# A change to a kernel

A Trainium2 kernel in raw Bass. Each change is traced through the code before it is run; then its result is given, and at the end why.

## The inputs

From the reference program:

~~~python
kernel_name = 'mk_adaln_ffn_d2_seqx_r4_790d44'
~~~

The reference program's inputs, by name, type and shape:

~~~text
x: float32 [4, 512, 512]
fside_BxSxS_0: float32 [4, 512, 512]
cond_512: float32 [4, 128]
L0_cond_w: float32 [512]
L0_cond_u: float32 [512]
L0_ffn_router_scale: float32 [512]
L0_ffn_gate_w: float32 [512, 8]
L0_ffn_gate_up: float32 [8, 512, 1024]
L0_ffn_down: float32 [8, 512, 512]
L0_ffn_per_expert_scale: float32 [8]
L1_cond_w: float32 [512]
L1_cond_u: float32 [512]
L1_ffn_Wg: float32 [512, 8]
L1_ffn_w1: float32 [8, 512, 2048]
L1_ffn_w2: float32 [8, 2048, 512]
~~~

## The kernel

This version passes the check below. Parts that the changes do not touch are left out, as marked.

~~~python
from contextlib import ExitStack, nullcontext
import numpy as np
import concourse.bass as bass
from concourse import mybir
F32 = mybir.dt.float32
F32R = mybir.dt.float32r
BF16 = mybir.dt.bfloat16
I32 = mybir.dt.int32
U32 = mybir.dt.uint32
ALU = mybir.AluOpType
ACT = mybir.ActivationFunctionType
AX = mybir.AxisListType
P = 128
B, T, D = 4, 512, 512
S = B * T
NT = S // P
KD = D // P
TB = T // P
E = 8
NQ = B * KD
F0 = 512
F1 = 2048
CAP = 640
NG = 40
# ... lines 25 to 37 stand in the diff
LATE = 8
F_LATE = 4 * NGRP - LATE
# ... lines 40 to 46 stand in the diff
CLIP = 30.0
assert NG * P == ROWS and 2 * S // P + E - 1 <= NGD
ROUTE_A, ROUTE_B = NT // 2 + 3, NT // 2 + 5
AHEAD = 4
PAIR = 2 * P
ROUTE = ((0, 0, NT), (1, 0, NT // 2), (1, NT // 2, NT))
def static_wait(eng, sem, value):
    if isinstance(value, int) and value <= 0:
        return
    eng.wait_ge(sem, value)
def adaln_moe_kernel(nc, x, x_t, fs_t, params, rowpar, gu, dn, wc, out):
    ctx = ExitStack()
    with ctx:
        def sb(name, shape, dt):
            return ctx.enter_context(nc.sbuf_tensor(name, shape, dt))
        def sem(name):
            return ctx.enter_context(nc.semaphore(name))
        hbuf = [nc.dram_tensor(f"hbuf{l}", (HROWS, DW), F32, kind="Internal").ap() for l in range(2)]
        ek_d = nc.dram_tensor("ek_d", (NQ, P, T), F32, kind="Internal").ap()
        ekv_d = nc.dram_tensor("ekv_d", (NQ, P, T), F32, kind="Internal").ap()
        eu_d = nc.dram_tensor("eu_d", (NQ, P, T), F32, kind="Internal").ap()
        ratio_d = nc.dram_tensor("ratio_d", (NQ, P, TB, P), F32, kind="Internal").ap()
        ident = sb("ident", [P, P], F32)
        tri = sb("tri", [P, P], BF16)
        ones = sb("ones", [P, P], BF16)
        iota_e = sb("iota_e", [P, E], F32)
        iota_m = sb("iota_m", [P, NT], F32)
        iota_t = sb("iota_t", [P, NTAB], F32)
        one8 = sb("one8", [P, E], F32)
        iota_c = sb("iota_c", [P, P], BF16)
        part_i = sb("part_i", [P, 1], I32)
        part = sb("part", [P, 1], F32)
        padrow = sb("padrow", [P, 1], F32)
        jrel = sb("jrel", [P, KJ], F32)
        sloti = sb("sloti", [P, 2, NT], I32)
        hif = sb("hif", [P, 2, NT], F32)
        lof = sb("lof", [P, 2, NT], F32)
# ... lines 84 to 89 stand in the diff
        rowp = sb("rowp", [P, B * P + E], F32)
        w_col = [par[:, 0:KD], par[:, 2 * KD:3 * KD]]
        u_col = [par[:, KD:2 * KD], par[:, 3 * KD:4 * KD]]
        rs_col = par[:, 4 * KD:5 * KD]
        gate = [par[:, 5 * KD + l * KD * E:5 * KD + (l + 1) * KD * E].rearrange("p (k e) -> p k e", k=KD)
                for l in range(2)]
        gate0s = sb("gate0s", [P, KD, E], F32)
        tsum = sb("tsum", [P, B], F32)
        tf = sb("tf", [P, B], F32)
        half = sb("half", [P, B], F32)
        gsc = sb("gsc", [P, B], F32)
        ew = sb("ew", [P, 2, KD], F32)
        dcy = sb("dcy", [P, 2, KD], F32)
        ssq = sb("ssq", [P, NT], F32)
        rms = sb("rms", [P, NT], F32)
# ... lines 105 to 124 left out
        eidi = sb("eidi", [P, NTAB], I32)
        chgi = sb("chgi", [P, NTAB], I32)
        vali = sb("vali", [P, NTAB], I32)
        moref = sb("moref", [P, 3, E + 1], F32)
        more = sb("more", [P, 3, E + 1], I32)
        slotf = sb("slotf", [P, 2, NT], F32)
        over = sb("over", [P, 2, NT], F32)
# ... lines 132 to 139 left out
        h_rows = at(0, "h_rows", [P, NT, D], F32)
        sgT = at(32, "sgT", [P, NQ, T], F32)
        zero = at(64, "zero", [P, DW], F32)
        iota_i = at(66.25, "iota_i", [P, P], I32)
# ... lines 144 to 153 left out
        sqj = at(a_at + 8, "sqj", [P, D], F32)
        dec0 = at(a_at + 10, "dec0", [P, B, KD], F32)
        wgu = at(0, "wgu", [P, 4, KD, 2 * F0], F32R)
        wdn = at(64, "wdn", [P, 4, KD, D], F32R)
        HK = KD // 2
        HALVES = (slice(0, HK), slice(HK, KD))
        def place_of(w, n):
            return w[:, bass.ds(n, 1), :, :].rearrange("p o k f -> p (o k) f")
        wplace = cmp_m[:, :, :].rearrange("p e j -> p (e j)")[:, 0:NTAB].bitcast(I32)
# ... lines 163 to 169 left out
        yb = [at(d_at + 120 + 2 * i, f"yb{i}", [P, D], F32) for i in range(2)]
        rgu = [at(d_at + 124 + 16 * i, f"rgu{i}", [P, KD, 2 * F0], F32) for i in range(2)]
        rdn = [at(d_at + 156 + 8 * i, f"rdn{i}", [P, KD, D], F32) for i in range(2)]
# ... lines 173 to 175 left out
        xin = [at(64 + 2 * i, f"xin{i}", [P, D], F32) for i in range(8)]
        rin = [at(d_at + (172 if i < 8 else 108) + 2 * i, f"rin{i}", [P, D], F32) for i in range(NT)]
        def tables(kb, l):
            return (at(kb, f"ohlo{l}", [P, 2, NT, P], BF16), at(kb + 8, f"ohhi{l}", [P, 2, NT, NG], BF16),
                    at(kb + 10.5, f"idxv{l}", [P, 2, NT, 2, NG], BF16))
        ohlo, ohhi, idxv = zip(tables(d_at + 140, 0), tables(32, 1))
        XTh = at(64, "XTh", [P, 2, KD, CAP], F32R)
        XTl = at(84, "XTl", [P, 2, KD, CAP], F32R)
        hth = [at(kb, f"hth{i}", [P, W4 + WB], F32R) for i, kb in enumerate((112, 115, 20, 23, 32, 35, 38, 41))]
        htl = [at(kb, f"htl{i}", [P, W4 + WB], F32R) for i, kb in enumerate((118, 121, 26, 29, 44, 47, 50, 53))]
        xg = [at(2.0625 * i, f"xg{i}", [P, DW], F32) for i in range(NTX)]
        yo = [at(128 + 2 * i, f"yo{i}", [P, D], F32) for i in range(5)]
# ... lines 188 to 192 left out
        def w1c(w, p):
# ... lines 194 to 197 left out
        def w2_place(c):
            return c % 2 if c < NCH - 2 else 2 + c % 2
        bank = [ctx.enter_context(nc.psum_tensor(f"bank{i}", [P, 512], F32)) for i in range(8)]
# ... lines 201 to 209 left out
        IDXB = [bank[6][:, 128:128 + 2 * NG], bank[0][:, 0:2 * NG]]
# ... lines 211 to 222 left out
        s_zout = sem("zero_filled")
# ... lines 224 to 227 left out
        s_idxp, s_idx = sem("slot_tokens_summed"), sem("slot_tokens")
        s_cw, s_cws = sem("token_weights"), [sem(f"token_weights_stored{l}") for l in range(2)]
        s_const = sem("pool_constants")
# ... lines 231 to 273 left out
        f_xg = [sem(f"F_rows_in{i}") for i in range(NTX)]
        f_w = [sem(f"F_weights_in{i}") for i in range(2)]
        f_wh1, f_wl1 = sem("F_w1_hi"), sem("F_w1_lo")
# ... lines 277 to 281 left out
        f_yo = sem("F_y_added")
# ... lines 283 to 290 left out
        def _(sp):
# ... lines 292 to 311 left out
            def store_h(b):
                sp.wait_ge(s_h, (b + 1) * KD)
                sp.dma_start(hbuf[0][b * T:(b + 1) * T, 0:D].rearrange("(j p) d -> p j d", p=P),
                             h_rows[:, b * TB:(b + 1) * TB, :]).then_inc(s_hs[0], 16)
            load_k(0)
            load_k(1)
            load_x(0)
            load_k(2)
            load_x(1)
            load_k(3)
            for q in range(NQ):
                b, ct = divmod(q, KD)
                store_e(q)
                if q + 4 < NQ:
                    load_k(q + 4)
                if q < 2:
                    load_x(q + 2)
                if q == 2:
                    sp.wait_ge(s_zero, 1)
# ... lines 331 to 336 stand in the diff
                        store_h(b - 1)
            store_h(B - 1)
            def store_cw(l):
                sp.wait_ge(s_cw, l + 1)
                sp.dma_start(hbuf[l][0:S, D:DW].rearrange("(j p) e -> p j e", p=P), prob[:, :, :])\
                  .then_inc(s_cws[l], 16)
            stage_ended(sp, end_c[0])
            half_cols = (slice(0, HK * 2 * F0), slice(HK * 2 * F0, KD * 2 * F0))
            for h in range(2):
                sp.dma_start(rgu[0][:, HALVES[h], :].rearrange("p k f -> p (k f)"), gu[0][:, half_cols[h]])\
                  .then_inc(d_rgu[0][h], 16)
            sp.dma_start(rdn[0][:, :, :].rearrange("p k f -> p (k f)"), dn[0]).then_inc(d_rdn[0], 16)
            store_cw(0)
            for p in range(2):
                sp.wait_ge(s_eko[p], 16 * NQ // 2)
# ... lines 352 to 355 left out
            def load_gu(t, p):
                e = sp.value_load(eidi[0:1, bass.ds(t, 1)], min_val=0, max_val=E - 1)
                c = sp.value_load(chgi[0:1, bass.ds(t, 1)], min_val=0, max_val=1)
                static_wait(sp, d_lgu, 2 * t - 2)
                for h in range(2):
                    sp.dma_start(rgu[p][:, HALVES[h], :].rearrange("p k f -> p (k f)"),
                                 gu[bass.ds(e, 1)].rearrange("o p f -> (o p) f")[:, half_cols[h]], cond=c,
                                 bounds_check="skip_entire_dma").then_inc(d_rgu[p][h], 16)
            def load_dn(t, p):
                e = sp.value_load(eidi[0:1, bass.ds(t, 1)], min_val=0, max_val=E - 1)
                c = sp.value_load(chgi[0:1, bass.ds(t, 1)], min_val=0, max_val=1)
                static_wait(sp, d_ldn, t - 1)
                sp.dma_start(rdn[p][:, :, :].rearrange("p k f -> p (k f)"),
                             dn[bass.ds(e, 1)].rearrange("o p f -> (o p) f"), cond=c,
                             bounds_check="skip_entire_dma").then_inc(d_rdn[p], 16)
# ... lines 371 to 418 left out
            for j in range(NT):
                sp.wait_ge(e_h, j + 1)
                sp.dma_start(hbuf[1][j * P:(j + 1) * P, 0:D], h_rows[:, j, :]).then_inc(s_hs[1], 16)
# ... lines 422 to 428 left out
            with sp.Fori(0, NGRP - 2) as G:
                for p in range(2):
                    load_w(2 * G + 2 + p, 2 * G + 2 + p, p)
            for p in range(2):
                sp.wait_ge(f_wl1, C_LATE + p + 1)
                sp.wait_ge(f_wl2v, p + 1)
                sp.dma_start(wrw[p][:, :], wc[NCH - 2 + p]).then_inc(f_w[p], 16)
# ... lines 436 to 438 left out
            sp.wait_ge(f_yo, 16 * NG)
        @block.gpsimd
        def _(pl):
            g = nc.gpsimd
            g.memset(zero[:, :], 0.0).then_inc(s_zero, 1)
            g.memset(ident[:, :], 0.0).then_inc(s_const, 1)
            g.memset(tri[:, :], 1.0).then_inc(s_const, 1)
            g.memset(ones[:, :], 1.0).then_inc(s_const, 1)
            g.memset(one8[:, :], 1.0).then_inc(s_const, 1)
            g.memset(tick[:, :], 0.0).then_inc(s_const, 1)
            g.iota(iota_i[:, :], [[1, P]], base=0, channel_multiplier=0).then_inc(s_const, 1)
            g.iota(part_i[:, :], [[0, 1]], base=0, channel_multiplier=1).then_inc(s_const, 1)
            pl.wait_ge(s_const, 7)
            g.affine_select(out=ident[:, :], in_=ident[:, :], compare_op=ALU.not_equal, fill=1.0, base=0,
                            pattern=[[-1, P]], channel_multiplier=1).then_inc(s_const, 1)
            g.affine_select(out=tri[:, :], in_=tri[:, :], compare_op=ALU.is_gt, fill=0.0, base=0,
                            pattern=[[1, P]], channel_multiplier=-1).then_inc(s_const, 1)
            g.tensor_copy(iota_t[:, :], iota_i[:, 0:NTAB]).then_inc(s_const, 1)
            g.tensor_copy(iota_c[:, :], iota_i[:, :]).then_inc(s_const, 1)
            g.tensor_copy(part[:, :], part_i[:, :]).then_inc(s_const, 1)
            pl.wait_ge(s_const, 12)
            g.tensor_copy(iota_e[:, :], iota_t[:, 0:E]).then_inc(s_const, 1)
            g.tensor_scalar(iota_m[:, :], iota_t[:, 0:NT], float(P), None, ALU.mult).then_inc(s_const, 1)
            g.tensor_scalar(padrow[:, :], part[:, :], float(S), None, ALU.add).then_inc(s_const, 1)
# ... lines 463 to 468 stand in the diff
                p = q % 2
                pl.wait_ge(s_e1, q + 1)
                static_wait(pl, s_db, q - 1)
                static_wait(pl, s_eko[p], 16 * (q // 2))
                g.tensor_scalar(cA["ek"][:, p, :], cA["e1"][:, p, :], E30, None, ALU.min).then_inc(s_ek, 1)
                static_wait(pl, s_nb, q - 1)
                static_wait(pl, s_kvo[p], 16 * (q // 2))
                pl.wait_ge(s_ek, q + 1)
                g.tensor_tensor(cA["ekv"][:, p, :], cA["ek"][:, p, :], cA["kT"][:, q % 4, :], ALU.mult)\
                 .then_inc(s_ekv, 1)
                pl.wait_ge(s_e20, q + 1)
                g.tensor_scalar(cA["e20"][:, q % 4, :], cA["e20"][:, q % 4, :], E30, None, ALU.min).then_inc(s_e2c, 1)
                static_wait(pl, s_np, q - 3)
                pl.wait_ge(s_e2c, q + 1)
                g.tensor_tensor(cA["e2k"][:, q % 4, :], cA["e20"][:, q % 4, :], cA["kT"][:, q % 4, :], ALU.mult)\
                 .then_inc(s_e2k, 1)
            def inverse_check(q):
                pl.wait_ge(s_r0, q + 1)
                static_wait(pl, s_rat, q - 1)
                g.tensor_tensor(cA["t"][:, q % 2, :], cA["dm"][:, q % 2, :], cA["r0"][:, q % 2, :], ALU.mult)\
# ... lines 489 to 494 left out
            def shifted(n, j0, j1):
                js, nj = slice(j0, j1), j1 - j0
# ... lines 497 to 500 left out
            def token_terms(n):
                l, j0, j1 = ROUTE[n]
                js, nj = slice(j0, j1), j1 - j0
                for k in range(2):
                    rel = jrel[:, k * NT + j0:k * NT + j1]
                    pl.wait_ge(s_hi, 2 * n + k + 1)
                    g.tensor_tensor(idxv[l][:, k, js, 0, :], ohhi[l][:, k, js, :],
                                    rel.unsqueeze(2).to_broadcast([P, nj, NG]), ALU.mult)
                    g.tensor_tensor(idxv[l][:, k, js, 1, :], ohhi[l][:, k, js, :],
                                    prel[:, k, js].unsqueeze(2).to_broadcast([P, nj, NG]), ALU.mult).then_inc(s_iv, 1)
            stage_ended(pl, end_c[0])
            pl.wait_ge(s_sq, NT)
            g.tensor_scalar(rstd[:, :], ssq[:, :], 1.0 / D, 1e-6, ALU.mult, ALU.add).then_inc(s_ms, 1)
# ... lines 514 to 516 left out
            g.tensor_tensor(ex9[:, :, :], ex9[:, :, :], rms[:, :].unsqueeze(2).to_broadcast([P, NT, E + 1]), ALU.mult)\
             .then_inc(s_lx, 1)
            pl.wait_ge(s_ex, 3)
            g.tensor_tensor(prob[:, :, :], ex9[:, :, 0:E], rsm[:, :].unsqueeze(2).to_broadcast([P, NT, E]), ALU.mult)\
             .then_inc(s_ex, 1)
            pl.wait_ge(s_ex, 4)
            g.tensor_tensor(prob[:, :, :], prob[:, :, :],
                            rowp[:, B * P:B * P + E].unsqueeze(1).to_broadcast([P, NT, E]), ALU.mult).then_inc(s_cw, 1)
            token_terms(0)
            pl.wait_ge(s_zout, 16 * NZ)
            pl.wait_ge(s_hs[0], 16 * B)
            pl.wait_ge(s_cws[0], 16)
            pl.wait_ge(s_idx, 1)
            def gather_d(t):
# ... lines 531 to 533 left out
                g.indirect_dma_start(xr[n][:, :], None, hbuf[0][:, :],
                                     bass.IndirectOffsetOnAxis(idx[0][:, t:t + 1], 0),
                                     bounds_check=HROWS - 1, oob_is_err=False).then_inc(d_xr[n], 16)
            def scatter_d(t):
# ... lines 538 to 540 left out
                g.indirect_dma_start(out[:, :], bass.IndirectOffsetOnAxis(idx[0][:, t:t + 1], 0), yb[t % 2][:, :], None,
                                     bounds_check=HROWS - 1, oob_is_err=True, compute_op=ALU.add).then_inc(d_yo, 16)
# ... lines 543 to 549 left out
            for t in range(NGD):
# ... lines 551 to 559 left out
                else:
                    if cond:
                        pl.wait_ge(c_nb, i)
                        g.tensor_tensor(cD["nf"][:, :], cD["nf"][:, :], cD["nb"][:, :], ALU.add).then_inc(c_s1, 1)
                    scatter_d(t - 1)
                    if cond:
                        pl.wait_ge(c_db, i)
                        g.tensor_tensor(cD["df"][:, :], cD["df"][:, :], cD["db"][:, :], ALU.add).then_inc(c_s2, 1)
                        pl.wait_ge(c_dd, i)
                        pl.wait_ge(c_s2, i)
                        g.tensor_tensor(cD["df"][:, :], cD["df"][:, :], cD["dd"][:, :], ALU.add).then_inc(c_den, 1)
                    if cond:
                        g.tensor_tensor(cD["e21"][:, :], cD["dd"][:, :], cD["kT"][:, :], ALU.mult).then_inc(c_dv, 1)
                        pl.wait_ge(c_dv, i)
                        pl.wait_ge(c_s1, i)
                        static_wait(pl, c_rat, i - 1)
                        g.tensor_tensor(cD["num"][:, :], cD["nf"][:, :], cD["e21"][:, :], ALU.add).then_inc(c_num, 1)
# ... lines 577 to 584 stand in the diff
                                         bass.IndirectOffsetOnAxis(idx[1][:, NTX * e + j:NTX * e + j + 1], 0),
                                         bounds_check=HROWS - 1, oob_is_err=False).then_inc(f_xg[j], 16)
# ... lines 587 to 596 stand in the diff
                 .then_inc(wl_sem, 1)
            lo_w(w1c, f_wh1, f_wl1, 0, 0)
            lo_w(w2c, f_wh2, f_wl2, 0, 0)
            token_terms(1)
            shifted(1, 0, NT // 2)
            shifted(2, NT // 2, NT)
            pl.wait_ge(s_ex, 7)
            g.tensor_tensor(prob[:, :, :], ex9[:, :, 0:E], rsm[:, :].unsqueeze(2).to_broadcast([P, NT, E]), ALU.mult)\
             .then_inc(s_cw, 1)
            token_terms(2)
            pl.wait_ge(s_hs[1], 16 * NT)
            pl.wait_ge(s_cws[1], 16)
# ... lines 609 to 627 stand in the diff
                    scatter_f(e - 1, j)
                if 2 * G + 3 < NCH:
                    lo_w(w1c, f_wh1, f_wl1, 2 * G + 3, 1)
                for j in added[3:4]:
                    scatter_f(e - 1, j)
            for n, j in enumerate(LAST):
                scatter_f(E - 1, j, n)
            pl.wait_ge(f_yo, 16 * NG)
            stage_ended(pl, end_f)
        @block.scalar
        def _(act):
            s = nc.scalar
            act.wait_ge(s_vset, 3)
            s.activation(tf[:, :], tsum[:, :], ACT.Sigmoid).then_inc(s_aset, 1)
            act.wait_ge(s_par, 32)
# ... lines 643 to 693 left out
            act.wait_ge(s_const, 8)
# ... lines 695 to 724 left out
            def hi_gu(t, p, n_in, h):
                c = act.value_load(chgi[0:1, bass.ds(t, 1)], min_val=0, max_val=1)
# ... lines 727 to 731 left out
                with act.If(c):
                    n = act.value_load(wplace[0:1, bass.ds(t, 1)], min_val=0, max_val=2)
                    s.activation(place_of(wgu, n)[:, HALVES[h], :], rgu[p][:, HALVES[h], :], ACT.Copy)
                s.activation(tick[0:1, 2 + 9 * h:3 + 9 * h], tick[0:1, 0:1], ACT.Copy).then_inc(d_hgu, 1)
            def hi_dn(t, p, n_in):
                c = act.value_load(chgi[0:1, bass.ds(t, 1)], min_val=0, max_val=1)
# ... lines 738 to 741 left out
                with act.If(c):
                    n = act.value_load(wplace[0:1, bass.ds(t, 1)], min_val=0, max_val=2)
# ... lines 744 to 800 left out
            def hi_w(half_of, wh_sem, c, p, n_in):
                act.wait_ge(f_w[p % 2], 16 * n_in)
                s.activation(half_of(wch, p), half_of(wrw, p % 2), ACT.Copy).then_inc(wh_sem, 1)
            for j in range(NT):
# ... lines 805 to 809 left out
                if j == 6:
                    hi_w(w1c, f_wh1, 0, 0, 1)
                if j == 7:
                    hi_w(w2c, f_wh2, 0, 0, 1)
# ... lines 814 to 831 left out
            for st in range(NTX):
                hi_xg(st, 0, slice(st * P, (st + 1) * P), TXS[st % 2])
            act.wait_ge(s_hs[1], 16 * NT)
            hi_w(w1c, f_wh1, 1, 1, 1)
            hi_h(0)
            for G in range(NGRP):
                e, g = divmod(G, 4)
                for q in range(4):
                    f = 4 * G + q
                    turns = TURNS[q] if g == 3 and e + 1 < E else ()
                    for j in turns[0:1]:
                        hi_xg(NTX * (e + 1) + j, 1 - e % 2, slice(j * P, (j + 1) * P), TXF)
                    if f + 1 < 4 * NGRP:
                        hi_h(f + 1)
                    for j in turns[1:2]:
# ... lines 847 to 857 stand in the diff
                    for n, j in enumerate(range(NTX) if e + 1 < E else LAST):
                        act.wait_ge(f_y, 4 * G + 4 if e + 1 < E else F_LATE + 1 + n)
                        s.activation(yo[j][:, :], bank[j][:, :], ACT.Copy,
                                     scale=wf[:, e % 2, j:j + 1]).then_inc(f_ye, 1)
            stage_ended(act, end_f)
        @block.tensor
        def _(pe):
            m = nc.tensor
            def turn_rows(bank_, rows, np_=P, width=P):
                for k in range(KD):
                    last = m.transpose(bank_[:, k * width:(k + 1) * width], rows(k), ident[0:np_, 0:np_])
                return last
            def turn_h(j):
                static_wait(pe, s_hte, j - 1)
                turn_rows(HTB[j % 2], lambda k: h_rows[:, j, k * P:(k + 1) * P]).then_inc(s_ht, 1)
# ... lines 873 to 886 left out
            pe.wait_ge(s_const, 17)
# ... lines 888 to 923 left out
            def ranks(n):
                l, j0, j1 = ROUTE[n]
# ... lines 926 to 928 left out
                m.matmul(RK[:, j0 * E:j1 * E], tri[:, :], msk[:, j0:j1, :].rearrange("p j e -> p (j e)"),
                         start=True, stop=False, skip_group_check=True)
                for j in range(j1 - 1):
                    c = max(j + 1, j0)
                    last = m.matmul(RK[:, c * E:j1 * E].rearrange("p (j e) -> p j e", e=E), ones[:, :],
                                    msk[:, j:j + 1, :].to_broadcast([P, j1 - c, E]),
                                    start=False, stop=(j == j1 - 2), skip_group_check=True)
                last.then_inc(s_rk, 1)
                if l == 1 and j1 == NT:
                    totals()
            def slot_tokens(n):
                l, j0, j1 = ROUTE[n]
                for k in range(2):
                    pe.wait_ge(s_oh, 2 * n + k + 1)
                    pe.wait_ge(s_iv, 2 * n + k + 1)
                    for j in range(j0, j1):
                        last = m.matmul(IDXB[l], ohlo[l][:, k, j, :],
                                        idxv[l][:, k, j, :, :].rearrange("p n g -> p (n g)"),
                                        start=(j0 == 0 and k == 0 and j == 0), stop=(j1 == NT and k == 1 and j == NT - 1),
                                        skip_group_check=True)
                if j1 == NT:
# ... lines 950 to 981 left out
            def down(t, p, n):
# ... lines 983 to 985 left out
                terms = list(products(p, ath, atl, place_of(wdn, n), place_of(wdn, n + 1), (YD,), D))
# ... lines 987 to 993 left out
            def place_now(t):
                return pe.value_load(wplace[0:1, bass.ds(t, 1)], min_val=0, max_val=2)
            def some_rows(t):
                if t >= NGD - 2 * S // P:
                    return nullcontext()
                return pe.If(pe.value_load(vali[0:1, bass.ds(t, 1)], min_val=0, max_val=1))
# ... lines 1000 to 1033 left out
            def hidden_part(bank_, sub, wp, xp, c, n):
                for k in range(KD):
                    for i, (w, a) in enumerate(((wch, XTh), (wch, XTl), (wcl, XTh))):
                        last = m.matmul(bank_[:, 0:n], w1c(w, wp)[:, k, sub * P:(sub + 1) * P],
# ... lines 1038 to 1108 left out
            def row_counts(e):
                return [pe.value_load(more[0:1, n, bass.ds(e, 1)], min_val=0, max_val=1) for n in range(3)]
            pe.wait_ge(s_more, 1)
            counts0 = row_counts(0)
            for st in range(NTX):
                turn_xg(st, st, 1, TXS[st % 2], st - 1)
            def hidden_first(four, five, not_four):
                pe.wait_ge(f_wl1, 1)
                hidden_part(bank[5], 0, 0, 0, 0, W3)
                pe.wait_ge(f_xl, NTX)
# ... lines 1119 to 1125 left out
            def stage_f(e, g, last, now, after):
                G, ep = 4 * e + g, e % 2
                for q in range(4):
                    f = 4 * G + q
                    turns = TURNS[q] if last and after else ()
                    for j in turns[0:1]:
                        turn_xg(j, j, e + 2, TXF, NTX * (e + 1) + j)
                    if q == 1:
                        pe.wait_ge(f_wl1, 2 * G + 2)
                    if q == 3 and (after or not last):
                        pe.wait_ge(f_wl1, 2 * G + 3)
                    ahead = last and q == 3
                    if ahead and after:
                        pe.wait_ge(f_xl, NTX * (e + 2))
# ... lines 1140 to 1142 left out
                    for j in turns[1:2]:
                        turn_xg(j, j, e + 2, TXF, NTX * (e + 1) + j)
                    if q == 0:
                        pe.wait_ge(f_wl2, 2 * G + 1)
                    if q == 2:
                        pe.wait_ge(f_wl2, 2 * G + 2)
# ... lines 1149 to 1163 left out
        def _(dve):
# ... lines 1165 to 1168 left out
            v.tensor_reduce(tsum[:, :], rowp[:, 0:B * P].rearrange("p (b t) -> p b t", b=B), AX.X, ALU.add)\
             .then_inc(s_vset, 1)
            dve.wait_ge(s_aset, 1)
            v.tensor_scalar(half[:, :], tf[:, :], 0.5, 0.5, ALU.mult, ALU.add).then_inc(s_vset, 1)
            v.tensor_scalar(gsc[:, :], tf[:, :], -0.2, -0.8, ALU.mult, ALU.add).then_inc(s_vset, 1)
            dve.wait_ge(s_aset, 4)
            dve.wait_ge(s_vset, 5)
            v.tensor_tensor(dec0[:, :, :], dcy[:, 0, :].unsqueeze(1).to_broadcast([P, B, KD]),
                            half[:, :].unsqueeze(2).to_broadcast([P, B, KD]), ALU.mult).then_inc(s_vset, 1)
            for l in range(2):
                for b in range(B):
                    v.tensor_scalar(dec[:, l, b, :], dcy[:, l, :], half[:, b:b + 1], None, ALU.mult)\
                     .then_inc(s_vset, 1)
            for k in range(KD):
                v.tensor_scalar(gate0s[:, k, :], gate[0][:, k, :], rs_col[:, k:k + 1], float(D) ** -0.5,
                                ALU.mult, ALU.mult).then_inc(s_vset, 1)
            dve.wait_ge(s_vset, 18)
            def scan(dst, src, d, reverse):
                st = slice(None, None, -1) if reverse else slice(None)
                return v.tensor_tensor_scan(dst[:, st], d.to_broadcast([P, T]), src[:, st], 0.0,
                                            ALU.mult, ALU.add)
# ... lines 1190 to 1204 left out
            def num_inverse(q):
                dve.wait_ge(s_np, q + 1)
                dve.wait_ge(s_r0, q + 1)
                v.tensor_tensor(NUM[q % 2][:, :], NUM[q % 2][:, :], cA["r0"][:, q % 2, :], ALU.mult).then_inc(s_a, 1)
            def ratio_a(q):
                dve.wait_ge(s_a, q + 1)
                dve.wait_ge(s_t, q + 1)
                v.scalar_tensor_tensor(NUM[q % 2][:, :], cA["t"][:, q % 2, :], 2.0, NUM[q % 2][:, :],
                                       ALU.subtract, ALU.mult).then_inc(s_rat, 1)
            def h_made(q):
# ... lines 1215 to 1217 left out
                v.scalar_tensor_tensor(cA["hT"][:, q % 4, :], NUM[q % 2][:, :], gsc[:, q // KD:q // KD + 1],
                                       sgT[:, q, :], ALU.mult, ALU.mult).then_inc(s_hT, 1)
            steps = [0]
            def link(ins):
                steps[0] += 1
                ins.then_inc(s_vr, 1)
                dve.wait_ge(s_vr, steps[0])
            def over_e(a):
                return a.unsqueeze(2).to_broadcast([P, a.shape[1], E])
            def pick(l, j0, j1):
                js = slice(j0, j1)
                dve.wait_ge(s_lg, (j1 // TB) * KD if l == 0 else NQ + j1)
                lg = logits_of(l, j0)[:, j0 * E:j1 * E].rearrange("p (j e) -> p j e", e=E)
                link(v.tensor_copy(lgs[:, js, :], lg))
                for j in range(j0, j1):
                    last = v.max(top[:, j, :], lgs[:, j, :])
                link(last)
                for j in range(j0, j1):
                    last = v.max_index(tix[:, j, :], top[:, j, :], lgs[:, j, :])
                link(last)
            def masks(n):
                l, j0, j1 = ROUTE[n]
                js, nj = slice(j0, j1), j1 - j0
                link(v.tensor_copy(tixf[:, js, :], tix[:, js, 0:2]))
# ... lines 1242 to 1244 left out
                link(last)
                v.tensor_tensor(msk[:, js, :], oh[:, 0, js, :], oh[:, 1, js, :], ALU.add).then_inc(s_mk, 1)
            def place(n):
                l, j0, j1 = ROUTE[n]
                js = slice(j0, j1)
                rank = RK[:, j0 * E:j1 * E].rearrange("p (j e) -> p j e", e=E)
                if l == 0:
                    dve.wait_ge(s_tot, 1)
                    link(v.tensor_tensor(cmp_m[:, :, :], TOT[:, 0:E].unsqueeze(2).to_broadcast([P, E, NT]),
                                         iota_m[:, :].unsqueeze(1).to_broadcast([P, E, NT]), ALU.is_gt))
                    link(v.tensor_reduce(ntile[:, :], cmp_m[:, :, :], AX.X, ALU.add))
                    link(v.tensor_tensor_scan(suf[:, ::-1], one8[:, :], ntile[:, ::-1], 0.0, ALU.mult, ALU.add))
                    link(v.tensor_scalar(base[:, :], suf[:, :], float(-P), float(NGD * P), ALU.mult, ALU.add))
                    dve.wait_ge(s_rk, n + 1)
                    link(v.tensor_tensor(pos[:, :, :], rank, base[:, :].unsqueeze(1).to_broadcast([P, NT, E]), ALU.add))
# ... lines 1260 to 1262 left out
                for k in range(2):
                    last = v.tensor_tensor(tmp8[:, k, js, :], oh[:, k, js, :], rank, ALU.mult)
                link(last)
                link(v.tensor_reduce(slotf[:, :, js], tmp8[:, :, js, :], AX.X, ALU.add))
                if l == 1:
                    link(v.tensor_scalar(over[:, :, js], slotf[:, :, js], float(CAP), float(ROWS), ALU.is_ge, ALU.mult))
                    for k in range(2):
                        last = v.scalar_tensor_tensor(slotf[:, k, js], tixf[:, js, k], float(CAP), slotf[:, k, js],
                                                      ALU.mult, ALU.add)
                    link(last)
                    link(v.tensor_tensor(slotf[:, :, js], slotf[:, :, js], over[:, :, js], ALU.add))
            def tile_tables():
                link(v.scalar_tensor_tensor(ends[:, :], suf[:, :], -1.0, ntile[:, :], ALU.mult, ALU.add))
                link(v.tensor_scalar(ends[:, :], ends[:, :], float(NGD), None, ALU.add))
                link(v.tensor_scalar(first[:, :], suf[:, 0:1], -1.0, float(NGD), ALU.mult, ALU.add))
                link(v.tensor_tensor(cmp_t[:, :, :], ends[:, :].unsqueeze(1).to_broadcast([P, NTAB, E]),
                                     iota_t[:, :].unsqueeze(2).to_broadcast([P, NTAB, E]), ALU.is_le))
                link(v.tensor_reduce(eidf[:, :], cmp_t[:, :, :], AX.X, ALU.add))
                sign = cmp_t[:, :, 0:3]
                link(v.tensor_scalar(eidf[:, :], eidf[:, :], float(E - 1), None, ALU.min))
                v.tensor_copy(eidi[:, :], eidf[:, :]).then_inc(s_tab, 1)
                link(v.memset(chgi[:, :], 1))
                v.tensor_tensor(chgi[:, 1:NG], eidf[:, 1:NG], eidf[:, 0:NG - 1], ALU.not_equal).then_inc(s_tab, 1)
                link(v.memset(sign[:, :, :], 0.0))
                link(v.tensor_tensor(sign[:, 1:NG, 0], eidf[:, 1:NG], eidf[:, 0:NG - 1], ALU.not_equal))
                link(v.tensor_scalar(sign[:, :, 0], sign[:, :, 0], -2.0, 1.0, ALU.mult, ALU.add))
                link(v.tensor_tensor_scan(sign[:, :, 2], sign[:, :, 0], sign[:, :, 1], 1.0, ALU.mult, ALU.add))
                v.tensor_scalar(wplace, sign[:, :, 2], 1.0, None, ALU.add).then_inc(s_tab, 1)
                v.tensor_tensor(vali[:, :], iota_t[:, :], first[:, 0:1].to_broadcast([P, NTAB]), ALU.is_ge)\
                 .then_inc(s_tab, 1)
                v.memset(chgi[:, NGD:NTAB], 0).then_inc(s_tab, 1)
            def expert_sizes():
                dve.wait_ge(s_tot, 2)
                link(v.memset(moref[:, :, :], 0.0))
                for n in range(2):
                    last = v.tensor_scalar(moref[:, n, 0:E], TOT[:, 0:E], float(LIM[n]), None, ALU.is_gt)
                link(last)
                link(v.tensor_tensor(moref[:, 0, :], moref[:, 0, :], moref[:, 1, :], ALU.subtract))
                link(v.tensor_scalar(moref[:, 2, :], moref[:, 0, :], -1.0, 1.0, ALU.mult, ALU.add))
                v.tensor_copy(more[:, :, :], moref[:, :, :]).then_inc(s_more, 1)
            def one_hots(n, row=iota_c):
                l, j0, j1 = ROUTE[n]
                js, nj = slice(j0, j1), j1 - j0
                link(v.tensor_copy(sloti[:, :, js], slotf[:, :, js]))
                link(v.tensor_scalar(sloti[:, :, js], sloti[:, :, js], 7, None, ALU.arith_shift_right))
                link(v.tensor_copy(hif[:, :, js], sloti[:, :, js]))
                link(v.scalar_tensor_tensor(lof[:, :, js], hif[:, :, js], float(-P), slotf[:, :, js],
                                            ALU.mult, ALU.add))
                v.tensor_scalar(prel[:, :, js], lof[:, :, js], -1.0, part[:, 0:1], ALU.mult, ALU.add)
                for k in range(2):
                    v.tensor_tensor(ohhi[l][:, k, js, :], hif[:, k, js].unsqueeze(2).to_broadcast([P, nj, NG]),
                                    row[:, 0:NG].unsqueeze(1).to_broadcast([P, nj, NG]), ALU.is_equal)\
                     .then_inc(s_hi, 1)
                for k in range(2):
                    v.tensor_tensor(ohlo[l][:, k, js, :], lof[:, k, js].unsqueeze(2).to_broadcast([P, nj, P]),
                                    row[:, 0:P].unsqueeze(1).to_broadcast([P, nj, P]), ALU.is_equal)\
                     .then_inc(s_oh, 1)
            def tokens_of_slots(l):
# ... lines 1321 to 1326 stand in the diff
                if n >= 2:
                    num_inverse(n - 2)
                if n < NQ:
                    num_scan(n, "nb", True, s_nb)
                if n == NQ:
                    pick(0, 0, TB)
                if 1 <= n <= NQ:
                    bound_a(n - 1)
                if n < NQ:
                    den_scan(n, "df", False, s_df)
                if n >= 2:
                    ratio_a(n - 2)
                if n < NQ:
                    den_scan(n, "db", True, s_db)
                if n >= 2:
# ... lines 1342 to 1350 left out
            def lo_gu(t, p, half):
                c = dve.value_load(chgi[0:1, bass.ds(t, 1)], min_val=0, max_val=1)
# ... lines 1353 to 1356 left out
                with dve.If(c):
                    n = dve.value_load(wplace[0:1, bass.ds(t, 1)], min_val=0, max_val=2)
# ... lines 1359 to 1361 left out
            def lo_dn(t, p):
                c = dve.value_load(chgi[0:1, bass.ds(t, 1)], min_val=0, max_val=1)
# ... lines 1364 to 1366 left out
                with dve.If(c):
                    n = dve.value_load(wplace[0:1, bass.ds(t, 1)], min_val=0, max_val=2)
# ... lines 1369 to 1371 left out
            def lo_x(t, p):
                dve.wait_ge(d_xh, t + 1)
                ex = dve.value_load(eidi[0:1, bass.ds(t, 1)], min_val=0, max_val=E - 1)
                v.tensor_copy(wd[:, p:p + 1], xr[t % XRD][:, bass.ds(ex + D, 1)])
# ... lines 1376 to 1382 left out
            def scans_num(q):
                d = dec[:, 1, :, :].rearrange("p b c -> p (b c)")[:, bass.ds(q, 1)]
# ... lines 1385 to 1387 left out
            def scans_den(q):
                d = dec[:, 1, :, :].rearrange("p b c -> p (b c)")[:, bass.ds(q, 1)]
# ... lines 1390 to 1399 left out
            def ratio1(q):
# ... lines 1401 to 1403 left out
                v.scalar_tensor_tensor(cD["rat"][:, :], cD["num"][:, :], -1.0, INV[:, :],
                                       ALU.mult, ALU.mult).then_inc(c_rat, 1)
# ... lines 1406 to 1411 left out
            for t in range(NGD):
# ... lines 1413 to 1418 left out
                v.scalar_tensor_tensor(ga[:, :], ga[:, :], wd[:, p:p + 1], UP[:, :], ALU.mult, ALU.mult)\
# ... lines 1420 to 1440 left out
            def h1(j):
                dve.wait_ge(e_sg, j + 1)
                dve.wait_ge(e_r[j // 8], 16 * 8)
                v.scalar_tensor_tensor(h_rows[:, j, :], xin[j % 8][:, :], gsc[:, j // TB:j // TB + 1],
                                       rin[j][:, :], ALU.mult, ALU.mult).then_inc(e_h, 1)
# ... lines 1446 to 1455 left out
            link(v.tensor_copy(ROWC, iota_c[:, :]))
            place(2)
            dve.wait_ge(s_ex, 5)
            v.tensor_reduce(sm[:, :], ex9[:, :, 0:E], AX.X, ALU.add).then_inc(s_sm, 1)
# ... lines 1460 to 1464 left out
            def lo_xg(st, par_next, cols, txb):
                dve.wait_ge(f_xh, st + 1)
                ex, j = divmod(st, NTX)
                v.tensor_copy(wf[:, ex % 2, j:j + 1], xg[j][:, D + ex:D + ex + 1])
# ... lines 1469 to 1481 left out
            for st in range(NTX):
                lo_xg(st, 0, slice(st * P, (st + 1) * P), TXS[st % 2])
            lo_h(0)
            for G in range(NGRP):
                e, g = divmod(G, 4)
                for q in range(4):
                    f = 4 * G + q
                    turns = TURNS[q] if g == 3 and e + 1 < E else ()
                    for j in turns[0:1]:
                        lo_xg(NTX * (e + 1) + j, 1 - e % 2, slice(j * P, (j + 1) * P), TXF)
                    if f + 1 < 4 * NGRP:
                        lo_h(f + 1)
                    for j in turns[1:2]:
                        lo_xg(NTX * (e + 1) + j, 1 - e % 2, slice(j * P, (j + 1) * P), TXF)
                    c = 2 * G + 1 + q // 2
                    if q in (0, 2) and C_LATE <= c < NCH:
                        lo_late(c)
                if g == 3 and e + 1 < E:
                    for j in range(NTX):
                        dve.wait_ge(f_ye, NTX * e + j + 1)
                        v.memset(bank[j][:, :], 0.0).then_inc(f_yz, 1)
            stage_ended(dve, end_f)
def kernel(x, fside_BxSxS_0, cond_512, L0_cond_w, L0_cond_u, L0_ffn_router_scale, L0_ffn_gate_w,
# ... lines 1505 to 1515 left out
    w1 = np.asarray(L1_ffn_w1).reshape(E, KD, P, NC1, HC).transpose(0, 3, 2, 1, 4).reshape(E * NC1, P, KD * HC)
    w2 = blocks(np.asarray(L1_ffn_w2).reshape(E * NC1, HC, D), HC // P)
    arrays = {
        "x": np.asarray(x).reshape(NT, P, D),
        "x_t": np.asarray(x).transpose(0, 2, 1).reshape(NQ, P, T),
        "fs_t": np.asarray(fside_BxSxS_0).transpose(0, 2, 1).reshape(NQ, P, T),
        "params": np.concatenate([cols(L0_cond_w), cols(L0_cond_u), cols(L1_cond_w), cols(L1_cond_u),
                                  cols(L0_ffn_router_scale), gates(L0_ffn_gate_w), gates(L1_ffn_Wg)], axis=1),
        "rowpar": np.concatenate([np.asarray(cond_512).reshape(-1), np.asarray(L0_ffn_per_expert_scale)]),
        "gu": blocks(L0_ffn_gate_up, KD),
        "dn": blocks(L0_ffn_down, KD),
        "wc": np.concatenate([w1, w2], axis=2),
    }
    arrays = {n: np.ascontiguousarray(a) for n, a in arrays.items()}
# ... lines 1530 to 1536 stand in the diff
~~~

## The check

Each version is built for the chip and then run in the instruction-level simulator with its race detector on. The run must end, and the outputs must be finite and agree with the reference within bounds. A version can fail by a data race, a semaphore race, a deadlock, NaN or inf, wrong values, a read of memory that it has not written, or a refusal by the build. The simulator fills memory that was never written with NaN and refuses most reads of bytes that still belong to an earlier tile. The race detector takes semaphore waits and drains, with what follows from them, as order. Queue order serves between TensorE's matmuls and transposes, except in the row-tile case below; on another engine it does not order a compute instruction's write after an earlier compute instruction's read, whatever the distance. It also counts as data races, when nothing orders them, two engines on one PSUM bank and 32-partition quadrant, reads included; two matmuls from different row tiles of one tiling mode into one bank and quadrant; and two Pool instructions in which different Q7 cores both read or both write the same 16 partitions, the cores being counted from each operand's start partition. A wait on an engine's compute instruction covers its earlier compute instructions. Most reads of SBUF or PSUM bytes last written under another tensor's name are refused, padding included.

## Change 1, to the kernel above

~~~diff
--- before.py
+++ after.py
@@ -25,13 +25,14 @@
 NTAB = NG + 4
 ROWS = E * CAP
 HROWS = S + P
+NTX = CAP // P
+OROWS = S + NTX * P
 DW = D + E
 HC = 256
 NC1 = F1 // HC
 W3, W4, WB = 3 * P, 4 * P, CAP - 3 * P
 PART = ((0, W4), (W4, WB))
 LIM = (W3, W4)
-NTX = CAP // P
 LAST = (4, 3, 0, 1, 2)
 NGRP = E * F1 // P // 4
 NCH = 2 * NGRP
@@ -40,7 +41,7 @@
 C_LATE = NCH - LATE // 2
 TURNS = ((0, 1), (2, 3), (4,), ())
 KJ = 2 * NT
-NZ = 3
+NZ = 2 + NTX
 XRD = 3
 NGD = NG - 1
 E30 = float(np.exp(np.float64(30.0)))
@@ -84,6 +85,9 @@
         prel = sb("prel", [P, 2, NT], F32)
         idx = [sb(f"idx{l}", [P, NG], I32) for l in range(2)]
         idxt = sb("idxt", [P, NG], F32)
+        padcol = sb("padcol", [P, E, NTX], F32)
+        padadd = sb("padadd", [P, NG], F32)
+        idxa = sb("idxa", [P, NG], I32)
         wd = sb("wd", [P, 2], F32)
         wf = sb("wf", [P, 2, NTX], F32)
         par = sb("par", [P, 5 * KD + 2 * KD * E], F32)
@@ -331,6 +335,8 @@
                     for l in range(2):
                         sp.dma_start(hbuf[l][S:HROWS, :], zero[:, :]).then_inc(s_zout, 16)
                     sp.dma_start(out[S:HROWS, :], zero[:, 0:D]).then_inc(s_zout, 16)
+                if 3 <= q < 2 + NTX:
+                    sp.dma_start(out[S + (q - 2) * P:S + (q - 1) * P, :], zero[:, 0:D]).then_inc(s_zout, 16)
                 if ct == 3:
                     copy_x(b)
                     if b >= 1:
@@ -463,6 +469,8 @@
             for k in range(2):
                 g.tensor_scalar(jrel[:, k * NT:(k + 1) * NT], iota_t[:, 0:NT], float(-NT), None, ALU.add)\
                  .then_inc(s_const, 1)
+            for j in range(NTX):
+                g.memset(padcol[:, :, j], float(P * j)).then_inc(s_const, 1)
             def carry_wait(c):
                 g.tensor_tensor(tick[0:1, c:c + 1], tick[0:1, 0:1], tick[0:1, 0:1], ALU.add)
             def bonus(q):
@@ -577,8 +585,8 @@
             scatter_d(NGD - 1)
             pl.wait_ge(d_yo, 16 * NGD)
             stage_ended(pl, end_d)
-            def gather_f(e):
-                for j in range(NTX):
+            def gather_f(e, j0=0, j1=NTX):
+                for j in range(j0, j1):
                     if e >= 1:
                         pl.wait_ge(f_xl, NTX * (e - 1) + j + 1)
                     g.indirect_dma_start(xg[j][:, :], None, hbuf[1][:, :],
@@ -587,10 +595,11 @@
             def scatter_f(e, j, n=None):
                 t = NTX * e + j
                 n = t if n is None else NTX * e + n
-                static_wait(pl, f_yo, 16 * n)
+                if n % NTX == 0:
+                    static_wait(pl, f_yo, 16 * n)
                 pl.wait_ge(f_ye, n + 1)
-                g.indirect_dma_start(out[:, :], bass.IndirectOffsetOnAxis(idx[1][:, t:t + 1], 0), yo[j][:, :], None,
-                                     bounds_check=HROWS - 1, oob_is_err=True, compute_op=ALU.add).then_inc(f_yo, 16)
+                g.indirect_dma_start(out[:, :], bass.IndirectOffsetOnAxis(idxa[:, t:t + 1], 0), yo[j][:, :], None,
+                                     bounds_check=OROWS - 1, oob_is_err=True, compute_op=ALU.add).then_inc(f_yo, 16)
             def lo_w(half_of, wh_sem, wl_sem, c, p):
                 pl.wait_ge(wh_sem, c + 1)
                 g.tensor_tensor(half_of(wcl, p), half_of(wrw, p), half_of(wch, p).bitcast(F32), ALU.subtract)\
@@ -609,19 +618,22 @@
             pl.wait_ge(s_idx, 2)
             gather_f(0)
             lo_w(w1c, f_wh1, f_wl1, 1, 1)
+            pl.wait_ge(s_idx, 3)
             for G in range(NGRP):
                 e, g4 = divmod(G, NGRP // E)
-                if g4 == 0 and e + 1 < E:
-                    gather_f(e + 1)
                 added = range(4 * g4, min(4 * g4 + 4, NTX)) if e >= 1 else ()
                 if 2 * G + 1 < C_LATE:
                     lo_w(w2c, f_wh2, f_wl2, 2 * G + 1, 1)
                 for j in added[0:1]:
                     scatter_f(e - 1, j)
+                if g4 == 1 and e + 1 < E:
+                    gather_f(e + 1, 0, 3)
                 if 2 * G + 2 < NCH:
                     lo_w(w1c, f_wh1, f_wl1, 2 * G + 2, 0)
                 for j in added[1:2]:
                     scatter_f(e - 1, j)
+                if g4 == 1 and e + 1 < E:
+                    gather_f(e + 1, 3, NTX)
                 if 2 * G + 2 < C_LATE:
                     lo_w(w2c, f_wh2, f_wl2, 2 * G + 2, 0)
                 for j in added[2:3]:
@@ -847,11 +859,10 @@
                         hi_xg(NTX * (e + 1) + j, 1 - e % 2, slice(j * P, (j + 1) * P), TXF)
                     if q == 0:
                         hi_w(w2c, f_wh2, 2 * G + 1, w2_place(2 * G + 1), G + 1)
-                    if q == 1 and 2 * G + 2 < NCH:
-                        hi_w(w1c, f_wh1, 2 * G + 2, 0, G + 2)
+                        if 2 * G + 2 < NCH:
+                            hi_w(w1c, f_wh1, 2 * G + 2, 0, G + 2)
                     if q == 2 and 2 * G + 2 < NCH:
                         hi_w(w2c, f_wh2, 2 * G + 2, w2_place(2 * G + 2), G + 2)
-                    if q == 3 and 2 * G + 3 < NCH:
                         hi_w(w1c, f_wh1, 2 * G + 3, 1, G + 2)
                 if g == 3:
                     static_wait(act, f_yo, 16 * NTX * e)
@@ -1321,6 +1332,12 @@
                 dve.wait_ge(s_idxp, l + 1)
                 link(v.tensor_scalar(idxt[:, :], IDXB[l][:, 0:NG], float(P), padrow[:, 0:1], ALU.mult, ALU.add))
                 v.tensor_tensor(idx[l][:, :], idxt[:, :], IDXB[l][:, NG:2 * NG], ALU.add).then_inc(s_idx, 1)
+                if l == 1:
+                    dve.wait_ge(s_const, 17 + NTX)
+                    link(v.tensor_tensor(idxt[:, :], idxt[:, :], IDXB[l][:, NG:2 * NG], ALU.add))
+                    link(v.scalar_tensor_tensor(padadd[:, :], idxt[:, :], float(S),
+                                                padcol[:, :, :].rearrange("p e j -> p (e j)"), ALU.is_ge, ALU.mult))
+                    v.tensor_tensor(idxa[:, :], idxt[:, :], padadd[:, :], ALU.add).then_inc(s_idx, 1)
             for n in range(NQ + 2):
                 if n < NQ:
                     num_scan(n, "nf", False, s_nf)
@@ -1530,7 +1547,7 @@
     nc = bacc.Bacc("TRN2", target_bir_lowering=False, num_devices=1)
     args = [nc.dram_tensor(n, a.shape, mybir.dt.from_np(a.dtype), kind="ExternalInput").ap()
             for n, a in arrays.items()]
-    out = nc.dram_tensor("out", (HROWS, D), F32, kind="ExternalOutput").ap()
+    out = nc.dram_tensor("out", (OROWS, D), F32, kind="ExternalOutput").ap()
     adaln_moe_kernel(nc, *args, out)
     r = run_bass_kernel_spmd(nc, [arrays], core_ids=[0])
     return r.results[0]["out"][:S].reshape(B, T, D)
~~~

### Trace

1. The diff, hunk by hunk.
- Constants: `NTX` moves up, `OROWS = S + NTX * P` = 2048 + 640 = 2688, and `NZ` goes from 3 to 7.
- SBUF: `padcol` [P,8,5], `padadd` [P,40], `idxa` [P,40], 160 bytes per partition each.
- SP: four more zero stores into `out` on `s_zout`.
- Pool constants: five memsets of `padcol` on `s_const`.
- `gather_f` takes a range `j0, j1`.
- `scatter_f`: waits on `f_yo` only when `n % NTX == 0`; indices come from `idxa`; bound is `OROWS - 1`.
- Pool F loop: `wait_ge(s_idx, 3)`; the gathers move from g4 == 0 to g4 == 1, split 3 + 2.
- ScalarE: `hi_w(w1c, ...)` for chunk 2G+2 moves from q 1 to q 0, and for 2G+3 from q 3 to q 2.
- VectorE `tokens_of_slots`: for l == 1, three more instructions on `idxt`, `padadd`, `idxa`, and one more `s_idx` increment.
- Host: `out` has OROWS rows.

2. Zero stores. `if 3 <= q < 2 + NTX` gives q = 3..6. q = 3 writes rows 2176..2303, q = 6 writes 2560..2687. With 2048..2175 from q == 2 the whole pad is covered. Stores: 2 + 1 + 4 = 7 = `NZ`. `pl.wait_ge(s_zout, 16 * NZ)` waits for the full total of 112, before any scatter. The stores read `zero` later than before. Who next overwrites KiB 64 (`wdn`, `xin`), and behind which wait, is in lines left out; this stays open.

3. `s_const`. Before: 7 + 5 + 3 + 2 = 17. Now 22 = `17 + NTX`. Does `pe.wait_ge(s_const, 17)` become ambiguous? All increments are from Pool instructions in one queue, and the first 17 precede the five new ones, as ScalarE's `wait_ge(s_const, 8)` already precedes later ones. The memset writes a strided fp32 SBUF slice from Pool, which is legal. `padcol` is read only after `wait_ge(s_const, 17 + NTX)`.

4. Index values. For a filled slot, `jrel` sums to j-16 and `prel` to token partition minus slot partition. So 128(j-16) + 2048 + p + (part - p) = 128j + part, below 2048. An empty slot gives 2048 + p. The test `idxt >= S` therefore marks exactly the empty slots, and `padcol` in "(e j)" order adds 128·j for column 5e + j. The maximum is 2048 + 127 + 512 = 2687 = `OROWS - 1`. No index is out of bounds.

5. Scatters in flight together. The Trainium skill's DMA page warns that accumulates on the same bytes lose an addition unless the earlier semaphore is waited for. Within one expert a token takes one slot, since the two picks are different experts; the empty slots of five tiles have disjoint pad blocks. Across experts, n = 5 waits for 80, n = 10 for 160, n = 35 for 560, each the full total issued so far. With `LAST`, n = 35..39, and only n = 35 waits. No byte is shared by scatters left unordered.

6. `yo` reuse and `f_yo`. ScalarE waits `16 * NTX * e` before writing `yo` of expert e. That is the total of all earlier experts, and expert e's own scatters cannot start before `f_ye`. The wait therefore stands for full completion.

7. `gather_f` at g4 == 1. For e = 0 the gathers of expert 1 wait `f_xl >= j + 1`, met by the turns of expert 0. Before it stands `scatter_f(e - 1, 4)`, whose `f_ye` comes at the end of expert e-1. Consumers `hi_xg(NTX * (e + 1) + j, ...)` run at g == 3. In the middle, G = 13 (e = 3), the gather waits for 15 + j + 1. No cycle appears.

8. ScalarE move. Does overwriting `wch` w1 place 0 at q 0 hit reads of chunk 2G? HC = 256 gives two sub-blocks, f = 4G and 4G + 1. The copy follows `hi_h(4G + 1)`, which consumes that hidden output; its wait is in lines left out, but it reads the matmul result. At q 2, chunk 2G+1 has f = 4G + 2 and 4G + 3, and `hi_h(4G + 3)` stands before. Pool's `wcl` write follows `wh_sem`, later still.

9. Deadlock from the move? ScalarE at q 0 waits `f_w[0] >= 16(G+2)`, the load of chunk 2G + 2, which needs the low halves of chunk 2G. Its `w2c` high half was made at q 2 of G-1. Late end: NCH = 64, C_LATE = 60. The load of 62 waits `f_wl2v >= 1`, from `lo_late(60)` at G = 29, q 2; ScalarE needs it at G = 30, q 0. The load of 63 needs `lo_late(61)` at G = 30, q 0, whose high half precedes in the ScalarE queue; it is needed at q 2. The guard `2 * G + 2 < NCH` also covers 2G + 3, because NCH is even. No cycle is found.

10. `tokens_of_slots(1)` on VectorE, in order:
 (a) `link(v.tensor_scalar(idxt[:, :], ...))` writes `idxt`, and `s_vr` is waited for.
 (b) `v.tensor_tensor(idx[l][:, :], idxt[:, :], ...).then_inc(s_idx, 1)` reads `idxt`. It is not inside `link`.
 (c) `dve.wait_ge(s_const, 17 + NTX)`.
 (d) `link(v.tensor_tensor(idxt[:, :], idxt[:, :], ...))` writes `idxt`.
 Is the write in (d) ordered after the read in (b)? The last wait on this engine's own completions is in (a), with a count reached before (b). The wait in (c) is on Pool constants set near the kernel's start, and nothing in them follows from (b). The wait inside `link` of (d) comes after (d) has been issued. VectorE never waits for `s_idx` here. The stated check does not accept VectorE queue order for a write after an earlier read, whatever the distance. All 128 partitions and all 160 bytes of `idxt` overlap.

11. Does anything excuse it? Elementwise, (d) would run behind (b), and the values would likely be right, so this is not a wrong-values case. The detector counts waits and drains, and none stands between. It is met on every schedule, once, ahead of the F-stage scatters.

12. The rest of the block. (d) is linked before the `scalar_tensor_tensor`, and that is linked before `idxa` is written. `idxa` is first written here, and Pool reads it after `wait_ge(s_idx, 3)`. Three increments in one queue (l = 0, then two for l = 1) meet 1, 2, 3 in order. The operand types are legal; int32 output from fp32 is the form that `idx` already uses.

13. Space grows by 480 bytes per partition. The total cannot be formed from the printed lines.

14. Weighing. The parallel scatters, the zero stores and the moved copies hold up on the printed lines. The certain fault is the unordered overwrite of `idxt` in (d) against the read in (b). The expected failure is a data race, with small risk from the unseen `zero` reuse and the space total.

Verdict before the run: it fails with a data race (chance of passing: 10 in 100).

### Result

The version passed the check. It also gave the right result on a Trainium2 chip.

## Why change 1 passed

A near version failed with a data race:

~~~text
RaceCondition: Single-core race (core 0)
READ(out) without proper synchronization with prior op WRITE(out) that updates F_y_added to 224, but this READ only waited on F_y_added >= 160. Both are SDMA packets (numbered per (queue, engine) ring, over the whole run, in the order their producers registered them): prior is packet #116 on SWDGE queue 0 (qPoolDynamic) engine 6; current is packet #117 on SWDGE queue 0 (qPoolDynamic) engine 6: same ring (engine 6), but no packet from #116 up to (not including) #117 carries DMB, and a bit on the later packet itself orders nothing before it. Remedy: DMB on the earlier packet (or one between them [cut]
[cut]
~~~

From that version to this one (the hunks that bear on the fault; 4 others are left out):

~~~diff
--- before.py
+++ after.py
@@ -26,4 +26,6 @@
 ROWS = E * CAP
 HROWS = S + P
+NTX = CAP // P
+OROWS = S + NTX * P
 DW = D + E
 HC = 256
@@ -41,5 +42,5 @@
 TURNS = ((0, 1), (2, 3), (4,), ())
 KJ = 2 * NT
-NZ = 3
+NZ = 2 + NTX
 XRD = 3
 NGD = NG - 1
@@ -85,4 +86,7 @@
         idx = [sb(f"idx{l}", [P, NG], I32) for l in range(2)]
         idxt = sb("idxt", [P, NG], F32)
+        padcol = sb("padcol", [P, E, NTX], F32)
+        padadd = sb("padadd", [P, NG], F32)
+        idxa = sb("idxa", [P, NG], I32)
         wd = sb("wd", [P, 2], F32)
         wf = sb("wf", [P, 2, NTX], F32)
@@ -332,4 +336,6 @@
                         sp.dma_start(hbuf[l][S:HROWS, :], zero[:, :]).then_inc(s_zout, 16)
                     sp.dma_start(out[S:HROWS, :], zero[:, 0:D]).then_inc(s_zout, 16)
+                if 3 <= q < 2 + NTX:
+                    sp.dma_start(out[S + (q - 2) * P:S + (q - 1) * P, :], zero[:, 0:D]).then_inc(s_zout, 16)
                 if ct == 3:
                     copy_x(b)
@@ -464,4 +470,6 @@
                 g.tensor_scalar(jrel[:, k * NT:(k + 1) * NT], iota_t[:, 0:NT], float(-NT), None, ALU.add)\
                  .then_inc(s_const, 1)
+            for j in range(NTX):
+                g.memset(padcol[:, :, j], float(P * j)).then_inc(s_const, 1)
             def carry_wait(c):
                 g.tensor_tensor(tick[0:1, c:c + 1], tick[0:1, 0:1], tick[0:1, 0:1], ALU.add)
@@ -588,8 +596,9 @@
                 t = NTX * e + j
                 n = t if n is None else NTX * e + n
-                static_wait(pl, f_yo, 16 * NTX * e)
+                if n % NTX == 0:
+                    static_wait(pl, f_yo, 16 * n)
                 pl.wait_ge(f_ye, n + 1)
-                g.indirect_dma_start(out[:, :], bass.IndirectOffsetOnAxis(idx[1][:, t:t + 1], 0), yo[j][:, :], None,
-                                     bounds_check=HROWS - 1, oob_is_err=True, compute_op=ALU.add).then_inc(f_yo, 16)
+                g.indirect_dma_start(out[:, :], bass.IndirectOffsetOnAxis(idxa[:, t:t + 1], 0), yo[j][:, :], None,
+                                     bounds_check=OROWS - 1, oob_is_err=True, compute_op=ALU.add).then_inc(f_yo, 16)
             def lo_w(half_of, wh_sem, wl_sem, c, p):
                 pl.wait_ge(wh_sem, c + 1)
@@ -610,8 +619,7 @@
             gather_f(0)
             lo_w(w1c, f_wh1, f_wl1, 1, 1)
+            pl.wait_ge(s_idx, 3)
             for G in range(NGRP):
                 e, g4 = divmod(G, NGRP // E)
-                if g4 == 0 and e + 1 < E:
-                    gather_f(e + 1)
                 added = range(4 * g4, min(4 * g4 + 4, NTX)) if e >= 1 else ()
                 if 2 * G + 1 < C_LATE:
@@ -1322,4 +1333,10 @@
                 link(v.tensor_scalar(idxt[:, :], IDXB[l][:, 0:NG], float(P), padrow[:, 0:1], ALU.mult, ALU.add))
                 v.tensor_tensor(idx[l][:, :], idxt[:, :], IDXB[l][:, NG:2 * NG], ALU.add).then_inc(s_idx, 1)
+                if l == 1:
+                    dve.wait_ge(s_const, 17 + NTX)
+                    link(v.tensor_tensor(idxt[:, :], idxt[:, :], IDXB[l][:, NG:2 * NG], ALU.add))
+                    link(v.scalar_tensor_tensor(padadd[:, :], idxt[:, :], float(S),
+                                                padcol[:, :, :].rearrange("p e j -> p (e j)"), ALU.is_ge, ALU.mult))
+                    v.tensor_tensor(idxa[:, :], idxt[:, :], padadd[:, :], ALU.add).then_inc(s_idx, 1)
             for n in range(NQ + 2):
                 if n < NQ:
@@ -1531,5 +1548,5 @@
     args = [nc.dram_tensor(n, a.shape, mybir.dt.from_np(a.dtype), kind="ExternalInput").ap()
             for n, a in arrays.items()]
-    out = nc.dram_tensor("out", (HROWS, D), F32, kind="ExternalOutput").ap()
+    out = nc.dram_tensor("out", (OROWS, D), F32, kind="ExternalOutput").ap()
     adaln_moe_kernel(nc, *args, out)
     r = run_bass_kernel_spmd(nc, [arrays], core_ids=[0])
~~~

The place most likely to break is five accumulating scatters of one expert in flight together. In `scatter_f`, `if n % NTX == 0` leaves only the first waiting, for `16 * n`.

The deciding rule is on the Trainium skill's DMA page: an accumulate beside another access of the same bytes must wait for the earlier DMA's semaphore.

Filled slots of one expert name different tokens. An empty slot gives 2048 + p in every tile. `padadd`, built with `ALU.is_ge` on `float(S)` and multiplied by `padcol`, adds 128·j, so each tile j has its own block. The largest index is 2687, `OROWS - 1`. Scatters of different experts are ordered by the full count, 80·e.

The near version had the same effective wait, `16 * NTX * e`, but used `idx[1]`. Its message fits: 160 is the wait for e = 2, and 224 = 16·14 is scatter n = 13, tile 3. Only expert 2 waits for 160, and only its tile 4 comes after tile 3, so the later access is tile 4. Both have empty slots pointing at the same pad rows. The lines that differ and decide it are `idxa` with `padcol` and `padadd`, and the larger `out` with its bound and zero stores.

The pad rows are discarded by `[:S]`, so that overlap could hardly spoil the returned result; the near version on a chip: not run.

The trace in hindsight. Step 10 went wrong, and step 11 called its finding certain "on every schedule". It took the write in `link(v.tensor_tensor(idxt[:, :], idxt[:, :], ...))` after the unlinked read in `v.tensor_tensor(idx[l][:, :], idxt[:, :], ...)` as a reported race.

The pair is as quoted, and no printed wait follows from the read's completion. Yet the checker passed it. Neither the printed code nor the result shows why, so the stated rule on a write after a read and this pass disagree here.

What the trace could have weighed is that the two are neighbours on one engine over identical access patterns. The Trainium skill says VectorE is strict FIFO, but also that a next op which is not held starts before the pipe has emptied, so its page gives no full fence here. Both instructions take the same elements in the same order, which makes harm on the chip unlikely, and the chip run was right. Step 14 and the verdict repeat the false certainty of steps 10 and 11.

Steps 4 and 5 did reach and close the real risk. Step 9's and step 7's counts recount correctly.

To carry over. When accumulating scatters lose their mutual waits, work out the index of every empty slot as well as every filled one, and check that scatters in flight together share no row, pad rows included. A same-engine overwrite after a read of the identical range deserves a doubt, not a certainty, where, as with `idxt` here, the overwriting instruction itself reads exactly that range in place.
